# A change to a kernel

A Trainium2 kernel in raw Bass. Each change is traced through the code before it is run; then its result is given, and at the end why.

## The inputs

From the reference program:

~~~python
kernel_name = 'mk_decoder_preln_d1_seqx_r4_c10cc1'
~~~

The reference program's inputs, by name, type and shape:

~~~text
x: float32 [2, 512, 1024]
pos_BxS: int32 [2, 512]
ctx_1024: float32 [2, 1024, 256]
L0_attn_q_weight: float32 [1024, 1024]
L0_attn_q_scale: float32 [1024]
L0_attn_k_weight: float32 [256, 1024]
L0_attn_k_scale: float32 [256]
L0_attn_v_weight: float32 [256, 1024]
L0_attn_v_scale: float32 [256]
L0_attn_o_weight: float32 [1024, 1024]
L0_attn_o_scale: float32 [1024]
L0_xattn_attn_read_w: float32 [256, 3, 4]
L0_xattn_attn_read_g: float32 [768]
L0_xattn_attn_read_b: float32 [768]
L0_xattn_qkv_w: float32 [3, 256, 256]
L0_xattn_attn_wod_w: float32 [264, 256]
L0_xattn_attn_wab_w: float32 [112, 256]
L0_xattn_attn_wab_b: float32 [112]
L0_xattn_attn_du_w: float32 [256, 8]
L0_xattn_attn_du_b: float32 [256]
L0_xattn_mlp_read_w: float32 [256, 2, 4]
L0_xattn_mlp_read_g: float32 [512]
L0_xattn_mlp_read_b: float32 [512]
L0_xattn_mlp_wod_w: float32 [264, 1024]
L0_xattn_mlp_wab_w: float32 [112, 1024]
L0_xattn_mlp_wab_b: float32 [112]
L0_xattn_mlp_du_w: float32 [256, 8]
L0_xattn_mlp_du_b: float32 [256]
L0_ffn_gate: float32 [8, 16]
L0_ffn_kernel: float32 [1024, 1024]
L0_ffn_bias: float32 [1024]
L0_ffn_lora_A: float32 [16, 32, 1024]
L0_ffn_lora_B: float32 [16, 1024, 32]
L0_ffn_lora_A_shared: float32 [32, 1024]
L0_ffn_lora_B_shared: float32 [1024, 32]
~~~

## The kernel

This version passes the check below. Parts that the changes do not touch are left out, as marked.

~~~python
from contextlib import ExitStack
import numpy as np
import concourse.bass as bass
from concourse import mybir
F32 = mybir.dt.float32
F32R = mybir.dt.float32r
F16 = mybir.dt.float16
BF16 = mybir.dt.bfloat16
I32 = mybir.dt.int32
ALU = mybir.AluOpType
ACT = mybir.ActivationFunctionType
AX_X = mybir.AxisListType.X
ds = bass.ds
P = 128
B, S, D = 2, 512, 1024
T = B * S
NT = T // P
KC = D // P
QT = S // P
LN_EPS = 1e-5
A_HD, A_KV = 32, 8
A_REP = D // A_HD // A_KV
KVD = A_KV * A_HD
QKV = D + 2 * KVD
# ... lines 25 to 27 left out
NI = A_KV * B
Q_BANKS = (0, 4, 5, 7)
Q_EARLY = NI // 2
# ... lines 31 to 37 left out
X_HD = H // X_NH
HALF = X_HD // 2
# ... lines 40 to 59 left out
MAGIC = 1.5 * 2.0 ** 23
TWO_PI = 2 * np.pi
TP1 = 6.28125
TP2 = float(np.float32(np.float16(TWO_PI - TP1)))
TP3 = float(TWO_PI - TP1 - TP2)
ROPE_INV = (np.float32(1) / np.power(np.float32(10000), np.arange(HALF, dtype=np.float32) / np.float32(HALF))).astype(np.float32)
# ... lines 66 to 70 left out
N_COLS = _at
# ... lines 72 to 78 left out
def build_program(nc, d, out):
    ctx = ExitStack()
    with ctx:
# ... lines 82 to 87 left out
        psum = ctx.enter_context(nc.psum_tensor("psum", [P, 8, 512], F32))
        cols = sb("cols", [P, N_COLS])
        rows = sb("rows", [P, N_ROWS])
        ident = sb("ident", [P, P])
        minus_half = sb("minus_half", [P, 4])
# ... lines 93 to 95 left out
        pos_i = sb("pos_i", [P, NT], I32)
        pos_f = sb("pos_f", [P, NT])
# ... lines 98 to 105 left out
        attT_hi, attT_lo = (region_a[:, n * KC * T // 2:(n + 1) * KC * T // 2].bitcast(F16).rearrange("p (i s) -> p i s", s=S) for n in range(2))
        o_in_hi, o_in_lo = (x.rearrange("p (c b) s -> p c (b s)", b=B) for x in (attT_hi, attT_lo))
        kern = region_a[:, :].bitcast(F16).rearrange("p (w c n) -> p w c n", w=2, c=KC)
        x_a = region_a[:, :].rearrange("p (t n) -> p t n", t=NT)
        q_in = region_a[:, :].rearrange("p (c n) -> p c n", c=KC)
        o_in = [region_w[:, u * D:(u + 1) * D] for u in range(2)]
        _o = QKV + D
        abs_kv, abs_q, abs_o = region_w[:, _o:_o + 2 * KVD], region_w[:, _o + 2 * KVD:_o + QKV], region_w[:, _o + QKV:_o + QKV + D]
# ... lines 114 to 118 left out
        scale_v = region_p[:, _o:_o + KVD]
# ... lines 120 to 122 left out
        ang = region_p[:, _o:_o + NT * HALF].rearrange("p (t f) -> p t f", f=HALF)
        _o += NT * HALF
        trig_n, trig_r = (region_p[:, _o + n * 2 * NT * HALF:_o + (n + 1) * 2 * NT * HALF].rearrange("p (k t f) -> p k t f", k=2, f=HALF)
# ... lines 126 to 139 left out
        ve = sb("ve", [P, 2, 1])
        rstd = sb("rstd", [P, 2, 1])
# ... lines 142 to 145 left out
        mean_w = v_g[:].rearrange("p b t e -> p (b t e)")[:, 0:P]
        m_neg = sb("m_neg", [P, 3, 16])
        o_sb, den_sb, att = (region_w[:, n * S:(n + 1) * S] for n in range(3))
# ... lines 149 to 199 left out
        kv_in = region_s[:, :].rearrange("p (c n) -> p c n", c=KC)
# ... lines 201 to 208 left out
        w_st = region_w[:, 3 * S:4 * S]
# ... lines 210 to 225 left out
        def wait_weights(eng, c, o=False):
            eng.wait_ge(w_loaded[c % 2], 16 * (c // 2 + 1) + (0 if c % 2 else 32) + (64 if o else 0))
# ... lines 228 to 245 left out
        s_const = sem("const_loaded")
        block = ctx.enter_context(nc.Block())
        x_slot = [sem(f"x_slot{u}_loaded") for u in range(4)]
        w_loaded = [sem(f"w_loaded{u}") for u in range(2)]
        signs_done, abs_summed = sem("signs_done"), sem("abs_summed")
        made = sem("constants_made")
        ln_step, ln_rstd = sem("ln_step"), sem("ln_rstd")
        xn_ready = sem("xn_ready")
        xT_done, xT_hi, xT_free = sem("xT_done"), sem("xT_hi"), sem("xT_free")
        means_done, c_ready = sem("weight_means_done"), sem("scales_ready")
# ... lines 256 to 258 left out
        ang_step, trig_done = sem("ang_step"), sem("trig_done")
# ... lines 260 to 266 left out
        o_copied, den_rec, att_ready, att_hi_ready, att_lo_ready = sem("o_copied"), sem("den_rec"), sem("att_ready"), sem("att_hi_ready"), sem("att_lo_ready")
        lora_loaded, lora_mm, lora_ready, lora_stored = sem("lora_loaded"), sem("lora_mm"), sem("lora_ready"), sem("lora_stored")
        xw_loaded = sem("xw_loaded")
        op_mm, y0_ready, x1_ready = sem("op_mm"), sem("y0_ready"), sem("x1_ready")
# ... lines 271 to 284 left out
        w_moved, w_hi_ready, w_lo_ready = sem("w_moved"), sem("w_hi_ready"), sem("w_lo_ready")
# ... lines 286 to 296 left out
        def _(sp):
            def load_x(i):
                sp.dma_start(x_a[:, i, :], d["x"][i * P:(i + 1) * P, :]).then_inc(x_slot[i % 4], 16)
            def load_q(c):
                sp.wait_ge(xT_done, c + 1)
                if c >= 2:
                    wait_weights(sp, c - 2)
# ... lines 304 to 311 stand in the diff
                b, m = n // 2, n % 2
                sp.wait_ge(qk_hi, n + 1)
# ... lines 314 to 338 stand in the diff
            for n in range(2, 4):
                store_k(n)
            sp.dma_start(c_o[:], d["scale_o"]).then_inc(lora_loaded, 16)
            sp.dma_start(rows[:], d["rows"]).then_inc(w2_loaded, 16)
            q_rows = q_scr.rearrange("a g b n s -> a (g b) n s")
            def store_q(i):
                sp.wait_ge(qk_hi, i + 5)
# ... lines 346 to 351 stand in the diff
                if b < 2:
                    sp.dma_start(b_scr[b * P:(b + 1) * P, :], b_eff[:, b, :]).then_inc(lora_stored, 16)
            k_rows = k_scr.rearrange("a g b n s -> a (g b) n s")
            def load_qk(t, k):
                i, u = t * 3 + k, k % 3
                sp.wait_ge(st_mm, 16 * i + 16)
                for part in range(3):
                    sp.dma_start(k_op[u][part * A_HD:(part + 1) * A_HD, :].bitcast(F32),
                                 k_rows[part % 2, ds(i, 1)].rearrange("o n s -> (o n) s")).then_inc(qk_loaded[u], 16)
                    sp.dma_start(qa_op[u][part * A_HD:(part + 1) * A_HD].bitcast(F32),
                                 q_rows[part // 2, ds(i, 1)].rearrange("o (j e) s -> (o e) j s", j=A_REP)).then_inc(qk_loaded[u], 16)
# ... lines 363 to 367 left out
                    sp.dma_start(qa_op[u][r:r + 1].rearrange("o j n -> o (j n)").bitcast(F32), src[:].bitcast(F32)).then_inc(m_loaded[u], 16)
            sp.sem_inc(st_mm, 48)
            for i in range(Q_EARLY):
# ... lines 371 to 377 stand in the diff
            for k in range(3):
# ... lines 379 to 384 stand in the diff
                    load_max(0, 0)
                store_adapters(i - Q_EARLY)
            def load_x(i, u):
                sp.dma_start(x_in[:, u, :], d["x"][ds(i * P, P), :] if not isinstance(i, int) else d["x"][i * P:(i + 1) * P, :]).then_inc(x_slot[u], 16)
# ... lines 389 to 403 stand in the diff
            load_qk(0, 3)
            load_max(0, 2)
            store_kern(0, 1)
            load_kern(2)
            with sp.Fori(0, A_ROUNDS) as t:
                for k in (2, 3, 4):
# ... lines 410 to 412 left out
                    load_kern(t * 3 + k + 1)
                    if k == 3:
                        sp.dma_start(ctx_parts[:, ds(t, 1), :], d["ctx"].rearrange("p w k n -> p (w k) n")[:, ds(t, 1), :]).then_inc(xw_loaded, 16)
# ... lines 416 to 418 left out
            load_kern(NI - 1)
# ... lines 420 to 422 left out
            load_x(0, 0)
            load_x(1, 1)
# ... lines 425 to 517 left out
            sp.sem_inc(f_mm, 1)
# ... lines 519 to 530 left out
        def _(pool):
            pool.memset(ident[:], 0.0).then_inc(made, 1)
            pool.memset(mean_w, 1.0 / D).then_inc(made, 1)
            pool.memset(minus_half[:], -0.5).then_inc(made, 1)
# ... lines 535 to 551 stand in the diff
            pool.wait_ge(made, 9)
            def values(t, k):
# ... lines 554 to 556 left out
                pool.tensor_copy(v_g[:, k % 3].rearrange("p t e -> p (t e)").unsqueeze(1), v_steps[:, ds(i, 1), :]).then_inc(vg_ready, 1)
            def pair(t, k, n):
# ... lines 559 to 561 left out
                pool.tensor_tensor(pair_sum[:, n], prob_a[:, 2 * n], prob_a[:, 2 * n + 1], ALU.add).then_inc(pair_ready, 1)
            def split(t, k):
                i = t * 3 + k
                pool.wait_ge(att_hi_ready, i + 1)
                pool.tensor_tensor(attT_lo[:, ds(i, 1), :], att.unsqueeze(1), attT_hi[:, ds(i, 1), :], ALU.subtract).then_inc(att_lo_ready, 1)
            def step(t, k, done=3, last=False):
# ... lines 568 to 571 left out
                if done > 1:
                    split(t, k - 2)
                pair(t, k, 0)
            pool.wait_ge(qk_lo, NI + 4)
            pool.memset(den_sel, 0.0).then_inc(made, 1)
            pool.wait_ge(made, 10)
            for n in range(QT):
                pool.memset(den_sel[:, n, n * A_HD // QT:(n + 1) * A_HD // QT], 1.0).then_inc(made, 1)
                pool.tensor_tensor(spread_32[:, n, :].rearrange("p (j e) -> p j e", j=A_REP),
                                   *(ident[:, n * A_HD // QT + m:P:A_HD].unsqueeze(2).broadcast_to([P, A_REP, A_HD]) for m in range(2)),
                                   ALU.add).then_inc(made, 1)
            pool.sem_inc(att_lo_ready, 1)
            pool.sem_inc(att_ready, 1)
            pool.sem_inc(den_done, 2)
            pool.wait_ge(lora_stored, 16 * (2 * NT + 2))
            pool.wait_ge(v_ready, NT + 2)
            pool.wait_ge(means_done, 3)
# ... lines 589 to 591 left out
            with pool.Fori(0, A_ROUNDS) as t:
                for k in (2, 3, 4):
                    step(t, k)
# ... lines 595 to 602 stand in the diff
            pool.memset(v_x, 1.0).then_inc(made, 1)
            for i in range(NT):
                pool.wait_ge(l_step, 5 * i + 5)
                pool.tensor_tensor(rstds[:, i:i + 1], ves[:], minus_half[:, 0:1], ALU.pow).then_inc(l_rstd, 1)
                if i == 1:
                    pool.wait_ge(l_rstd, 2)
                    for r in (32, 96):
                        pool.memset(kr[r:r + 32, :].bitcast(F32), 1.0).then_inc(made, 1)
                    pool.wait_ge(made, 22)
                    pool.memset(x_mask, 0.0).then_inc(made, 1)
                    pool.wait_ge(made, 23)
                    pool.affine_select(out=x_mask[:, S - P:], in_=x_mask[:, S - P:], compare_op=ALU.is_ge, fill=-1e30, base=0,
                                       pattern=[[-1, P]], channel_multiplier=1).then_inc(made, 1)
                pool.wait_ge(y_step, 10 * i + 10)
                pool.tensor_tensor(rs3[:], ve3[:], minus_half[:, 0:3], ALU.pow).then_inc(y_rstd, 1)
            def split_shared():
                pool.wait_ge(xw_loaded, 16 * 7)
                pool.tensor_scalar(lora_as, lora_as, F_GAIN, None, ALU.mult).then_inc(made, 1)
                pool.wait_ge(made, 25)
                pool.tensor_copy(lora_at[:, :, 0, RANK:], lora_as).then_inc(made, 1)
                pool.wait_ge(made, 26)
                pool.tensor_tensor(lora_at[:, :, 1, RANK:], lora_as, lora_at[:, :, 0, RANK:], ALU.subtract).then_inc(made, 1)
# ... lines 625 to 640 left out
            def write(k, i, h):
# ... lines 642 to 644 left out
                pool.tensor_tensor(a3, sp_b[:, 0:H].rearrange("p (s r) -> p s r", s=HS).unsqueeze(3).broadcast_to([P, HS, RH, C - 1]),
                                   sp_b[:, H:].rearrange("p (r c) -> p r c", r=RH).unsqueeze(1).broadcast_to([P, HS, RH, C - 1]),
                                   ALU.mult).then_inc(W["da_ready"][k], 1)
                pool.wait_ge(W["abar_ready"][k], i + 1)
                pool.tensor_tensor(h_a.rearrange("p (s r c) -> p s r c", s=HS, r=RH), h3[:, :, :, 0:C - 1], a3,
                                   ALU.mult).then_inc(W["ha_ready"][k], 1)
            def round_(i, u, first, second, dense, done):
                if first:
# ... lines 653 to 656 left out
                    pool.tensor_tensor(rs3[:, 0:2], ve3[:, 0:2], minus_half[:, 0:2], ALU.pow).then_inc(y2_rstd, 1)
                if second:
                    write(1, i - 1, h_mid[1 - u])
                    pool.wait_ge(f_step, 5 * i)
                    pool.tensor_tensor(rstd[:, 0, :], ves[:], minus_half[:, 0:1], ALU.pow).then_inc(f_rstd, 1)
# ... lines 662 to 665 left out
        def _(act):
            def turned_hi(i):
                act.wait_ge(xT_done, i + 1)
                for h in range(2):
                    act.activation(xnT_hi[:, 4 * h:4 * h + 4, i * P:(i + 1) * P],
                                   psum[:, 2 * (i % 2) + h, :].rearrange("p (c n) -> p c n", c=4), ACT.Copy).then_inc(xT_hi, 1)
# ... lines 672 to 681 stand in the diff
                act.activation(stage[n][0], psum[:, 4 + n % 2, :], ACT.Identity, scale=c_k[:, n % 2:n % 2 + 1]).then_inc(qk_hi, 1)
            def q_hi(i):
                act.wait_ge(qk_mm, i + 5)
                act.wait_ge(staged_out[i % 4], K_STORED + 32 * (i // 4))
                act.activation(stage_q(i)[0], psum[:, Q_BANKS[i % 4], :], ACT.Identity, scale=c_q[:, i // 2:i // 2 + 1]).then_inc(qk_hi, 1)
            for i in range(4):
                turned_hi(i)
# ... lines 689 to 704 stand in the diff
                sign_q(c)
# ... lines 706 to 728 stand in the diff
                               psum[:, n, :].rearrange("p (c b r) -> p b c r", c=KC, b=NT), ACT.Copy).then_inc(lora_ready, 1)
            def max_hi(t, k):
# ... lines 731 to 735 left out
            for i in range(Q_EARLY, NI):
                q_hi(i)
                if i == Q_EARLY + 4:
                    max_hi(0, 0)
            act.sem_inc(pv_done, 4)
            act.sem_inc(pair_ready, 2)
# ... lines 742 to 859 left out
            def round_(i, u, first, second, dense, done):
# ... lines 861 to 883 left out
                if first:
                    act.wait_ge(y2T_mm, i + 1)
                    for n in range(4):
                        act.activation(ynT[:, n, :], psum[:, 7, n * P:(n + 1) * P], ACT.Identity,
                                       scale=cols[:, g2 + n:g2 + n + 1], bias=cols[:, b2 + n:b2 + n + 1]).then_inc(y2T_ready, 1)
# ... lines 889 to 894 left out
                    act.preload_act_table_set("natural_log_exp_and_others")
            act.preload_act_table_set("natural_log_exp_and_others")
# ... lines 897 to 925 stand in the diff
                for h in range(2):
                    dve.bn_stats(st[:, u, h, :], x_a[:, i, h * 512:(h + 1) * 512]).then_inc(ln_step, 1)
                dve.wait_ge(ln_step, 4 * i + 2)
                dve.bn_aggr(mv[:, u, :], st[:, u]).then_inc(ln_step, 1)
                dve.wait_ge(ln_step, 4 * i + 3)
                dve.tensor_scalar(ve[:, u, :], mv[:, u, 1:2], LN_EPS, None, ALU.add).then_inc(ln_step, 1)
            def apply(i):
                u = i % 2
                dve.wait_ge(ln_rstd, i + 1)
                dve.tensor_scalar(x_a[:, i, :], x_a[:, i, :], mv[:, u, 0:1], rstd[:, u, 0:1],
                                  ALU.subtract, ALU.mult).then_inc(xn_ready, 1)
            def turned_lo(i):
                for h in range(2):
                    dve.wait_ge(xT_hi, 2 * i + h + 1)
# ... lines 940 to 956 stand in the diff
                dve.scalar_tensor_tensor(stage[n][1], psum[:, 4 + n % 2, :], c_k[:, n % 2:n % 2 + 1], stage[n][0].bitcast(F32),
                                         ALU.mult, ALU.subtract).then_inc(qk_lo, 1)
            def value_rows(i):
                dve.wait_ge(v_mm, i + 1)
                dve.scalar_tensor_tensor(v_heads[:, :, i, :], psum[:, 7 - i % 2, 0:KVD].rearrange("p (g e) -> p g e", e=A_HD), V_GAIN,
                                         c_v.rearrange("p (g e) -> p g e", e=A_HD), ALU.mult, ALU.mult).then_inc(v_ready, 1)
            def q_lo(i):
                dve.wait_ge(qk_hi, i + 5)
                dve.scalar_tensor_tensor(stage_q(i)[1], psum[:, Q_BANKS[i % 4], :], c_q[:, i // 2:i // 2 + 1], stage_q(i)[0].bitcast(F32),
                                         ALU.mult, ALU.subtract).then_inc(qk_lo, 1)
            statistics(0)
            statistics(1)
            apply(0)
            for i in range(2, 4):
                statistics(i)
                apply(i - 1)
                turned_lo(i - 2)
# ... lines 974 to 1009 stand in the diff
            for i in range(Q_EARLY):
# ... lines 1011 to 1016 stand in the diff
            for m in range(2):
                for h in range(2):
                    dve.wait_ge(lora_mm, 2 * m + h + 1)
                    dve.tensor_copy(b_eff[:, m, h * 512:(h + 1) * 512], psum[:, 4 + 2 * m + h, :]).then_inc(c_ready, 1)
            for n in range(R4):
                dve.wait_ge(lora_ready, n + 1)
                dve.tensor_tensor(a_lo[:, :, :, n * R8:(n + 1) * R8], psum[:, n, :].rearrange("p (c b r) -> p b c r", c=KC, b=NT),
                                  a_hi[:, :, :, n * R8:(n + 1) * R8], ALU.subtract).then_inc(c_ready, 1)
            dve.wait_ge(means_done, 3)
            for h in range(2):
                dve.scalar_tensor_tensor(c_o[:, h * 512:(h + 1) * 512], psum[:, 5 + h, :], 1e-8, c_o[:, h * 512:(h + 1) * 512],
                                         ALU.max, ALU.mult).then_inc(c_ready, 1)
            def maximum(t, k, n):
                i = t * 3 + k
                dve.wait_ge(s_mm, 16 * i + n + 1)
                dve.tensor_reduce(m_neg[:, k % 3, n:n + 1], psum[:, 1 + (16 * k + n) % 3, :], AX_X, ALU.max, negate=True).then_inc(s_max, 1)
            def max_lo(t, k):
                i = t * 3 + k
                dve.wait_ge(m_hi_ready, i + 1)
                dve.tensor_tensor(m_lo[:], psum[0:16, 6, 0:P], m_hi[:].bitcast(F32), ALU.subtract).then_inc(m_lo_ready, 1)
            dve.wait_ge(made, 4)
            dve.tensor_reduce(den_mask, ident[:, 1:P:A_HD // QT], AX_X, ALU.add, negate=True)
            for i in range(Q_EARLY, NI):
# ... lines 1040 to 1056 left out
            def normalise(t, k):
# ... lines 1058 to 1060 left out
                dve.wait_ge(att_lo_ready, i + 1)
                dve.tensor_tensor(att, o_sb, psum[:, 7, :], ALU.mult).then_inc(att_ready, 1)
            def kern_lo(t, k):
                dve.wait_ge(w_hi_ready, t * 3 + k + 1)
                dve.scalar_tensor_tensor(w_lo, w_st, F_GAIN, w_hi, ALU.mult, ALU.subtract).then_inc(w_lo_ready, 1)
# ... lines 1066 to 1084 left out
            step(0, 1, done=1)
            with dve.Fori(0, A_ROUNDS) as t:
                for k in (2, 3, 4):
# ... lines 1088 to 1098 stand in the diff
                    dve.wait_ge(op_mm, 2 * i + h + 1)
                    if h == 0 and h_done is not None:
                        dve.wait_ge(hT_mm, h_done)
                    dve.scalar_tensor_tensor(y0[:, h * 512:(h + 1) * 512], psum[:, h, :], 1.0 / V_GAIN, c_o[:, h * 512:(h + 1) * 512],
                                             ALU.mult, ALU.mult).then_inc(y0_ready, 1)
                dve.wait_ge(y0_ready, 2 * i + 4)
                dve.wait_ge(x_slot[u], 32 + 16 * use)
                dve.tensor_tensor(x1[:, ds(i, 1), :], y0.unsqueeze(1), x_in[:, u:u + 1, :], ALU.add).then_inc(x1_ready, 1)
                wait_apart(dve, (x1_ready, i + 1))
                for h in range(2):
                    dve.bn_stats(st[:, 0, h, :], x1[:, ds(i, 1), h * 512:(h + 1) * 512]).then_inc(l_step, 1)
# ... lines 1110 to 1112 left out
                dve.tensor_copy(mvs[:, ds(2 * i, 2)], mv[:, 0, :]).then_inc(l_step, 1)
                dve.tensor_scalar(ves[:], mv[:, 0, 1:2], LN_EPS, None, ALU.add).then_inc(l_step, 1)
                dve.wait_ge(l_rstd, i + 1)
                dve.tensor_scalar(h_st, x1[:, ds(i, 1), :].rearrange("p o n -> p (o n)"), mvs[:, ds(2 * i, 1)], rstds[:, ds(i, 1)],
                                  ALU.subtract, ALU.mult).then_inc(h_ready, 1)
            def read(i):
# ... lines 1119 to 1127 left out
                dve.tensor_scalar(ve3[:], mv3[:, :, 1], LN_EPS, None, ALU.add).then_inc(y_step, 1)
                dve.wait_ge(y_rstd, i + 1)
                dve.wait_ge(rT_mm, i + 1)
                for o in range(3):
                    for h in range(2):
                        dve.tensor_scalar(yn[:, o * H + h * P:o * H + (h + 1) * P].rearrange("p (c n) -> p c n", c=4), y[h][:, :, o, :],
                                          mv3[:, o, 0:1], rs3[:, o:o + 1], ALU.subtract, ALU.mult).then_inc(yn_ready, 1)
            def rope(i):
                dve.wait_ge(qkv_mm, i + 1)
                qk = psum[:, 4, :].rearrange("p (h e f) -> p h e f", e=2, f=HALF)
                to = rot.rearrange("p (h e f) -> p h e f", e=2, f=HALF)
                other = rope_a.rearrange("p (h f) -> p h f", f=HALF)
                def angle(k):
                    return trig[:, k, ds(i, 1), :].broadcast_to([P, 2 * X_NH, HALF])
                for e in range(2):
                    dve.tensor_tensor(to[:, :, e, :], qk[:, :, e, :], angle(1), ALU.mult).then_inc(rope_step, 1)
                for e in range(2):
                    dve.tensor_tensor(other, qk[:, :, 1 - e, :], angle(0 if e else 2), ALU.mult).then_inc(rope_step, 1)
                    dve.wait_ge(rope_step, 6 * i + 9 + 2 * e)
                    dve.tensor_tensor(to[:, :, e, :], to[:, :, e, :], other, ALU.add).then_inc(rope_step, 1)
                    dve.wait_ge(rope_step, 6 * i + 10 + 2 * e)
            def split(i):
# ... lines 1150 to 1156 stand in the diff
            rope(0)
            with dve.Fori(0, NT // 2 - 1) as it:
                for u in range(2):
                    i = it * 2 + 1 + u
                    read(i)
                    split(i - 1)
                    residual(i + 1, u, it + 2, i + 1)
                    rope(i)
            def x_maximum(i, m):
# ... lines 1166 to 1168 left out
                dve.tensor_tensor_reduce(x_masked[(16 * i + m) % 3][:, 0:w], psum[:, (16 * i + m) % 3, 0:w], x_mask[:, S - w:], -1.0, 3e38,
                                         ALU.add, ALU.min, accum_out=m_neg[:, i % 3, 4 * j + qt:4 * j + qt + 1]).then_inc(xs_max, 1)
            def x_max_lo(i):
                dve.wait_ge(xm_hi, i + 1)
                dve.tensor_tensor(m_lo[:], psum[0:16, 3, 0:P], m_hi[:].bitcast(F32), ALU.subtract).then_inc(xm_lo, 1)
# ... lines 1174 to 1176 left out
            dve.wait_ge(made, 24)
# ... lines 1178 to 1180 left out
            split(NT - 2)
# ... lines 1182 to 1323 left out
        def _(pe):
            pe.sem_inc(xT_free, 4)
            pe.wait_ge(made, 4)
            def turn_x(i):
                pe.wait_ge(xn_ready, i + 1)
                pe.wait_ge(xT_free, 2 * i + 2)
                for c in range(KC):
                    mm = pe.transpose(psum[:, 2 * (i % 2) + c // 4, (c % 4) * P:(c % 4 + 1) * P], x_a[:, i, c * P:(c + 1) * P], ident[:])
                mm.then_inc(xT_done, 1)
            def project(bank, width, weights, tokens, swap=False, chunks=range(KC)):
                for c in chunks:
                    for part in range(2):
                        x = (xnT_hi, xnT_lo)[part]
                        w = weights(c)
                        mm = pe.matmul(psum[:, bank, 0:width], *((x[:, c, tokens], w) if swap else (w, x[:, c, tokens])),
                                       start=(c == 0 and part == 0), stop=(c == KC - 1 and part == 1))
# ... lines 1340 to 1345 left out
            def project_v(i):
                pe.wait_ge(v_ready, i + 1)
                if i == 1:
                    pe.wait_ge(c_ready, 2)
                project(7 - i % 2, KVD, lambda c: sign_qkv[:, c, D + KVD:QKV], slice(i * P, (i + 1) * P), swap=True).then_inc(v_mm, 1)
# ... lines 1351 to 1384 stand in the diff
                return project(Q_BANKS[u], S, lambda c: sign_qkv[:, c, ds(g * P, P)], slice(u % 2 * S, (u % 2 + 1) * S), chunks=chunks)
            for i in range(Q_EARLY):
                if i == 2:
                    pe.wait_ge(c_ready, 3)
# ... lines 1389 to 1392 left out
            pe.wait_ge(c_ready, 4)
            pe.wait_ge(qk_lo, Q_EARLY + 4)
# ... lines 1395 to 1399 left out
                    mm.then_inc(lora_mm, 1)
            for n in range(R4):
                for c in range(KC):
# ... lines 1403 to 1409 stand in the diff
            pe.wait_ge(lora_ready, R4)
            pe.wait_ge(c_ready, 4 + 4 + R4)
            pe.sem_inc(s_max, 3)
# ... lines 1413 to 1427 left out
            for i in range(Q_EARLY, NI):
                if i == Q_EARLY + 1:
                    pe.wait_ge(c_ready, 4 + 4 + R4 + 2)
# ... lines 1431 to 1434 left out
                if i == Q_EARLY + 4:
# ... lines 1436 to 1460 left out
            def denominators(t, k, n):
                i = t * 3 + k
                pe.wait_ge(pair_ready, 2 * i + n + 3)
                if n == 0:
                    pe.wait_ge(att_ready, i + 1)
                for q in range(QT):
                    for j in range(A_REP):
                        mm = pe.matmul(psum[j * 32:(j + 1) * 32, 7, 0:P], den_sel[:, q, :], pair_sum[:, n, j, q * P:(q + 1) * P],
                                       start=(n == 0 and q == 0), stop=(n == 1 and q == QT - 1))
                mm.then_inc(den_done, 1)
            def spread_inverse(t, k):
                i = t * 3 + k
                pe.wait_ge(den_rec, 3 * i + 3)
                for q in range(QT):
                    mm = pe.matmul(psum[:, 7, q * P:(q + 1) * P], spread[:, q, :], den_parts, start=True, stop=True)
                mm.then_inc(den_spread, 1)
            def step(t, k, done=3, left=2):
                for n in range(16):
# ... lines 1479 to 1483 left out
                    if n == 1 and done > 1:
                        spread_inverse(t, k - 2)
                    if n in (2, 4, 6) and done > 0:
                        values(t, k - 1, n // 2)
                    if n in (7, 10) and done > 0:
                        denominators(t, k - 1, n // 10)
# ... lines 1490 to 1495 left out
            pe.wait_ge(made, 18)
            step(0, 1, done=1)
            pe.wait_ge(made, 19)
            with pe.Fori(0, A_ROUNDS) as t:
                for k in (2, 3, 4):
                    step(t, k)
            for i in (NI - 2, NI - 1):
                step(0, i, left=NI - 1 - i)
# ... lines 1504 to 1514 stand in the diff
                for n in range(begin, end):
                    mm = pe.matmul(psum[:, h, :], (o_in_hi, o_in_lo)[n % 2][:, n // 2, ds(i * P, P)], sign_o[:, n // 2, h * 512:(h + 1) * 512],
                                   start=(n == 0), stop=(n == 2 * KC - 1))
                if end == 2 * KC:
                    mm.then_inc(op_mm, 1)
            def turn(bank, src, n, done):
# ... lines 1521 to 1526 stand in the diff
                turn(6, rot, 4, rT_mm)
            def x_score(i, m):
# ... lines 1529 to 1537 left out
            def x_round(i, first=False, last=False):
                pe.wait_ge(h_ready, i + 1)
                turn(2, h_st, KC, hT_mm)
                if not last:
                    out_proj(i + 1, 0, 0, OP_HT)
                else:
                    pe.wait_ge(y0_ready, 2 * NT + 2)
# ... lines 1545 to 1556 left out
                if not last:
                    out_proj(i + 1, 0, OP_HT)
                    out_proj(i + 1, 1, 0, OP_YN)
# ... lines 1560 to 1565 left out
                if not last:
                    out_proj(i + 1, 1, OP_YN)
# ... lines 1568 to 1574 left out
                                       start=(k == 0), stop=(k == 1))
                mm.then_inc(qkv_mm, 1)
# ... lines 1577 to 1584 stand in the diff
            x_round(NT - 1, last=True)
            def x_turn_max(i):
# ... lines 1587 to 1790 left out
~~~

## The check

Each version is built for the chip and then run in the instruction-level simulator with its race detector on. The run must end, and the outputs must be finite and agree with the reference within bounds. A version can fail by a data race, a semaphore race, a deadlock, NaN or inf, wrong values, a read of memory that it has not written, or a refusal by the build. The simulator fills memory that was never written with NaN and refuses most reads of bytes that still belong to an earlier tile.

## Change 1, to the kernel above

~~~diff
--- before.py
+++ after.py
@@ -304,8 +304,8 @@
                 sp.dma_start(q_in[:, c, :], d["w_q"][:, c, :]).then_inc(w_loaded[c % 2], 16)
             def load_o(c):
                 if c >= 2:
-                    sp.wait_ge(signs_done, 10 + 2 * (c - 1))
-                    sp.wait_ge(abs_summed, 6 + c - 2)
+                    sp.wait_ge(signs_done, 20 + 2 * (c - 1))
+                    sp.wait_ge(abs_summed, 14 + c - 2)
                 wait_weights(sp, KC - 2 + c if c < 2 else c - 2, o=c >= 2)
                 sp.dma_start(o_in[c % 2], d["w_o"][:, c, :]).then_inc(w_loaded[c % 2], 16)
             def store_k(n):
@@ -314,25 +314,23 @@
                 sp.wait_ge(qk_lo, n + 1)
                 for part in range(2):
                     sp.dma_start(k_scr[part, 4 * m:4 * m + 4, b], stage[n][part].bitcast(F32)).then_inc(staged_out[n], 16)
-            for i in range(2):
-                load_x(i)
-            sp.dma_start(pos_i[:], d["pos"]).then_inc(s_const, 16)
-            sp.dma_start(cols[:], d["cols"]).then_inc(s_const, 16)
-            sp.dma_start(scale_v, d["scale_v"]).then_inc(s_const, 16)
-            for i in range(2, 4):
+            for i in range(4):
                 load_x(i)
             for u in range(2):
                 sp.dma_start(kv_in[:, 4 * u:4 * u + 4, :], d["w_kv"][:, 4 * u:4 * u + 4, :]).then_inc(w_loaded[0], 16)
+            sp.dma_start(cols[:], d["cols"]).then_inc(s_const, 16)
+            sp.dma_start(scale_v, d["scale_v"]).then_inc(s_const, 16)
+            sp.dma_start(pos_i[:], d["pos"]).then_inc(s_const, 16)
             for i in range(4, NT):
                 sp.wait_ge(x_slot[i - 4], 16)
                 load_x(i)
             sp.wait_ge(w_loaded[0], 32)
             for c in range(4):
                 load_q(c)
-            store_k(0)
-            load_q(4)
-            store_k(1)
-            for c in range(5, KC):
+            for n in range(2):
+                load_q(4 + n)
+                store_k(n)
+            for c in range(6, KC):
                 load_q(c)
             load_o(0)
             load_o(1)
@@ -346,6 +344,9 @@
                 sp.wait_ge(qk_lo, i + 5)
                 for part in range(2):
                     sp.dma_start(q_rows[part, i], stage_q(i)[part].bitcast(F32)).then_inc(staged_out[i % 4], 16)
+            kern_in = d["kern"].rearrange("p c (h n) -> p (c h) n", h=2)
+            def load_kern(i):
+                sp.dma_start(w_st.unsqueeze(1), kern_in[:, ds(i, 1), :]).then_inc(w_moved, 16)
             def store_adapters(b):
                 for n, part in enumerate((a_hi, a_lo)):
                     sp.dma_start(a_scr[n, b], part[:, b].rearrange("p c r -> p (c r)")).then_inc(lora_stored, 16)
@@ -371,7 +372,6 @@
                 store_q(i)
                 if i + 2 < KC:
                     load_o(i + 2)
-            kern_in = d["kern"].rearrange("p c (h n) -> p (c h) n", h=2)
             sp.wait_ge(made, 8)
             for u in range(4):
                 sp.wait_ge(staged_out[u], K_STORED + 64)
@@ -379,6 +379,8 @@
                 load_qk(0, k)
             sp.wait_ge(lora_ready, R4)
             sp.wait_ge(c_ready, 4 + 4 + R4)
+            sp.wait_ge(abs_summed, 14 + KC - 1)
+            load_kern(0)
             for i in range(Q_EARLY, NI):
                 store_q(i)
                 if i == Q_EARLY + 5:
@@ -389,15 +391,12 @@
             for u in range(4):
                 sp.wait_ge(staged_out[u], K_STORED + 32 * NI // 4)
             sp.wait_ge(c_ready, 4 + 4 + R4 + 2)
-            def load_kern(i):
-                sp.dma_start(w_st.unsqueeze(1), kern_in[:, ds(i, 1), :]).then_inc(w_moved, 16)
             def store_kern(t, k):
                 i = t * 3 + k
                 wait_apart(sp, (w_lo_ready, i + 1))
                 for n, part in enumerate((w_hi, w_lo)):
                     sp.dma_start(kern_scr[n, :, ds(i, 1), :], part.unsqueeze(1)).then_inc(w_moved, 16)
             sp.wait_ge(lora_stored, 16 * (2 * NT + 2))
-            load_kern(0)
             load_max(0, 1)
             store_kern(0, 0)
             load_kern(1)
@@ -535,17 +534,20 @@
             pool.wait_ge(made, 1)
             pool.affine_select(out=ident[:], in_=ident[:], compare_op=ALU.not_equal, fill=1.0, base=0,
                                pattern=[[-1, P]], channel_multiplier=1).then_inc(made, 1)
+            def inverse_root(i):
+                u = i % 2
+                pool.wait_ge(ln_step, 4 * i + 4)
+                pool.tensor_tensor(rstd[:, u, :], ve[:, u, :], minus_half[:, 0:1], ALU.pow).then_inc(ln_rstd, 1)
+            inverse_root(0)
+            inverse_root(1)
             for u in range(2):
                 pool.memset(q_op[u][:].bitcast(F32), 0.0).then_inc(made, 1)
             pool.wait_ge(made, 6)
             for u in range(2):
                 pool.memset(k_op[u][A_MAX:A_ROWS, :].bitcast(F32), 1.0).then_inc(made, 1)
+            for i in range(2, NT):
+                inverse_root(i)
             pool.wait_ge(made, 8)
-            with pool.Fori(0, NT // 2) as it:
-                for u in range(2):
-                    i = it * 2 + u
-                    pool.wait_ge(ln_step, 4 * i + 4)
-                    pool.tensor_tensor(rstd[:, u, :], ve[:, u, :], minus_half[:, 0:1], ALU.pow).then_inc(ln_rstd, 1)
             for u in range(4):
                 pool.wait_ge(staged_out[u], K_STORED + 64)
             pool.memset(k_op[2][A_MAX:A_ROWS, :].bitcast(F32), 1.0).then_inc(made, 1)
@@ -595,8 +597,6 @@
             step(0, NI - 2)
             step(0, NI - 1, last=True)
             pair(0, NI - 1, 1)
-            split(0, NI - 2)
-            split(0, NI - 1)
             pool.wait_ge(att_lo_ready, NI + 1)
             pool.wait_ge(pv_done, 4 + QT * NI)
             pool.wait_ge(w_moved, 48 * NI)
@@ -672,10 +672,12 @@
             def sign_q(c):
                 wait_weights(act, c)
                 act.activation(sign_qkv[:, c, 0:D], q_in[:, c, :], ACT.Sign).then_inc(signs_done, 1)
+                act.wait_ge(signs_done, 4 + 2 * c + 1)
+                act.activation(q_in[:, c, :] if c else abs_q, q_in[:, c, :], ACT.Abs).then_inc(signs_done, 1)
             def sign_out(c):
                 wait_weights(act, c, o=True)
                 act.activation(sign_o[:, c, :], o_in[c % 2], ACT.Sign).then_inc(signs_done, 1)
-                act.wait_ge(signs_done, 10 + 2 * c + 1)
+                act.wait_ge(signs_done, 20 + 2 * c + 1)
                 act.activation(o_in[c % 2] if c else abs_o, o_in[c % 2], ACT.Abs).then_inc(signs_done, 1)
             def k_hi(n):
                 act.wait_ge(qk_mm, n + 1)
@@ -689,16 +691,18 @@
             act.wait_ge(w_loaded[0], 32)
             for u in range(2):
                 act.activation(sign_qkv[:, 4 * u:4 * u + 4, D:QKV], kv_in[:, 4 * u:4 * u + 4, :], ACT.Sign).then_inc(signs_done, 1)
+            for u in range(2):
+                act.wait_ge(signs_done, 1 + u)
+                act.activation(kv_in[:, 4 * u:4 * u + 4, :], kv_in[:, 4 * u:4 * u + 4, :], ACT.Abs).then_inc(signs_done, 1)
+            turned_hi(4)
             act.wait_ge(c_ready, 2)
             k_hi(0)
-            turned_hi(4)
+            turned_hi(5)
             k_hi(1)
-            turned_hi(5)
+            turned_hi(6)
             sign_q(0)
-            turned_hi(6)
-            sign_q(1)
             turned_hi(7)
-            for c in range(2, 4):
+            for c in range(1, 4):
                 sign_q(c)
             k_hi(2)
             for c in range(4, 6):
@@ -706,23 +710,23 @@
             k_hi(3)
             for c in range(6, KC):
                 sign_q(c)
-            act.wait_ge(signs_done, 10)
-            act.wait_ge(abs_summed, 6)
+            act.wait_ge(signs_done, 20)
+            act.wait_ge(abs_summed, 14)
             for n in range(R4):
                 act.dma_start(lora_in[:, R4 + n, :], d["lora_b"][n]).then_inc(lora_loaded, 16)
             act.dma_start(gate_b, d["gate_b"]).then_inc(lora_loaded, 16)
             act.dma_start(gate_a, d["gate_a"]).then_inc(lora_loaded, 16)
             for n in range(R4):
                 act.dma_start(lora_in[:, n, :], d["lora_a"][n]).then_inc(lora_loaded, 16)
+            act.wait_ge(c_ready, 3)
+            for i in range(Q_EARLY):
+                q_hi(i)
+                sign_out(i)
             act.wait_ge(trig_done, 1)
             for k in range(2):
                 act.activation(trig[:, k], trig_r[:, k], ACT.Sin).then_inc(trig_done, 1)
             act.wait_ge(trig_done, 2)
             act.activation(trig[:, 2], trig[:, 0], ACT.Copy, scale=-1.0).then_inc(trig_done, 1)
-            act.wait_ge(c_ready, 3)
-            for i in range(Q_EARLY):
-                q_hi(i)
-                sign_out(i)
             for n in range(R4):
                 act.wait_ge(lora_mm, 5 + n)
                 act.activation(a_hi[:, :, :, n * R8:(n + 1) * R8],
@@ -897,29 +901,30 @@
             run_rounds(act, round_)
         @block.vector
         def _(dve):
-            dve.wait_ge(s_const, 48)
-            dve.tensor_copy(pos_f[:], pos_i[:]).then_inc(ang_step, 1)
-            dve.wait_ge(ang_step, 1)
-            for f in range(HALF):
-                dve.tensor_scalar(ang[:, :, f], pos_f[:], float(ROPE_INV[f]), None, ALU.mult).then_inc(ang_step, 1)
-            dve.wait_ge(ang_step, 1 + HALF)
-            n_step = 1 + HALF
-            def link(ins):
-                nonlocal n_step
-                ins.then_inc(ang_step, 1)
-                n_step += 1
-                dve.wait_ge(ang_step, n_step)
-            for k in range(2):
-                n, r = trig_n[:, k], trig_r[:, k]
-                link(dve.tensor_scalar(n, ang, float(1 / TWO_PI), 0.25 * k, ALU.mult, ALU.add))
-                link(dve.tensor_scalar(n, n, MAGIC, None, ALU.add))
-                link(dve.tensor_scalar(n, n, -MAGIC, None, ALU.add))
-                link(dve.scalar_tensor_tensor(r, n, -TP1, ang, ALU.mult, ALU.add))
-                link(dve.scalar_tensor_tensor(r, n, -TP2, r, ALU.mult, ALU.add))
-                link(dve.scalar_tensor_tensor(r, n, -TP3, r, ALU.mult, ALU.add))
-                link(dve.tensor_scalar(r, r, float(k * np.pi / 2), 3.1415925, ALU.add, ALU.min))
-                link(dve.tensor_scalar(r, r, -3.1415925, None, ALU.max))
-            dve.sem_inc(trig_done, 1)
+            def angles():
+                dve.wait_ge(s_const, 48)
+                dve.tensor_copy(pos_f[:], pos_i[:]).then_inc(ang_step, 1)
+                dve.wait_ge(ang_step, 1)
+                for f in range(HALF):
+                    dve.tensor_scalar(ang[:, :, f], pos_f[:], float(ROPE_INV[f]), None, ALU.mult).then_inc(ang_step, 1)
+                dve.wait_ge(ang_step, 1 + HALF)
+                n_step = 1 + HALF
+                def link(ins):
+                    nonlocal n_step
+                    ins.then_inc(ang_step, 1)
+                    n_step += 1
+                    dve.wait_ge(ang_step, n_step)
+                for k in range(2):
+                    n, r = trig_n[:, k], trig_r[:, k]
+                    link(dve.tensor_scalar(n, ang, float(1 / TWO_PI), 0.25 * k, ALU.mult, ALU.add))
+                    link(dve.tensor_scalar(n, n, MAGIC, None, ALU.add))
+                    link(dve.tensor_scalar(n, n, -MAGIC, None, ALU.add))
+                    link(dve.scalar_tensor_tensor(r, n, -TP1, ang, ALU.mult, ALU.add))
+                    link(dve.scalar_tensor_tensor(r, n, -TP2, r, ALU.mult, ALU.add))
+                    link(dve.scalar_tensor_tensor(r, n, -TP3, r, ALU.mult, ALU.add))
+                    link(dve.tensor_scalar(r, r, float(k * np.pi / 2), 3.1415925, ALU.add, ALU.min))
+                    link(dve.tensor_scalar(r, r, -3.1415925, None, ALU.max))
+                dve.sem_inc(trig_done, 1)
             def statistics(i):
                 u = i % 2
                 dve.wait_ge(x_slot[i % 4], 16 * (i // 4 + 1))
@@ -940,17 +945,19 @@
                     dve.tensor_tensor(xnT_lo[:, 4 * h:4 * h + 4, i * P:(i + 1) * P],
                                       psum[:, 2 * (i % 2) + h, :].rearrange("p (c n) -> p c n", c=4),
                                       xnT_hi[:, 4 * h:4 * h + 4, i * P:(i + 1) * P], ALU.subtract).then_inc(xT_free, 1)
-            def add_abs(total, w):
-                dve.tensor_reduce(total, w.rearrange("p c n -> p n c"), AX_X, ALU.add, apply_absolute_value=True).then_inc(abs_summed, 1)
-            def abs_query(part):
-                if part == 0:
-                    for c in range(KC - 2, KC):
-                        wait_weights(dve, c)
-                add_abs(abs_q[:, part * 256:(part + 1) * 256], q_in[:, :, part * 256:(part + 1) * 256])
+            def abs_kv_sum(c):
+                if c > 1:
+                    dve.wait_ge(abs_summed, c - 1)
+                dve.tensor_tensor(abs_kv, kv_in[:, c, :], kv_in[:, 0, :] if c == 1 else abs_kv, ALU.add).then_inc(abs_summed, 1)
+            def abs_query(c):
+                dve.wait_ge(signs_done, 4 + 2 * c + 2)
+                if c > 1:
+                    dve.wait_ge(abs_summed, 7 + c - 1)
+                dve.tensor_tensor(abs_q, q_in[:, c, :], abs_q, ALU.add).then_inc(abs_summed, 1)
             def abs_out(c):
-                dve.wait_ge(signs_done, 10 + 2 * c + 2)
+                dve.wait_ge(signs_done, 20 + 2 * c + 2)
                 if c > 1:
-                    dve.wait_ge(abs_summed, 6 + c - 1)
+                    dve.wait_ge(abs_summed, 14 + c - 1)
                 dve.tensor_tensor(abs_o, o_in[c % 2], abs_o, ALU.add).then_inc(abs_summed, 1)
             def k_lo(n):
                 dve.wait_ge(qk_hi, n + 1)
@@ -974,36 +981,44 @@
             apply(3)
             for i in range(2, 4):
                 turned_lo(i)
-            dve.wait_ge(w_loaded[0], 32)
-            for n in range(2):
-                add_abs(abs_kv[:, n * KVD:(n + 1) * KVD], kv_in[:, :, n * KVD:(n + 1) * KVD])
             statistics(4)
+            statistics(5)
+            apply(4)
+            apply(5)
+            dve.wait_ge(signs_done, 4)
+            for c in range(1, KC):
+                abs_kv_sum(c)
+            turned_lo(4)
+            statistics(6)
+            dve.wait_ge(s_const, 48)
             dve.wait_ge(means_done, 1)
             dve.scalar_tensor_tensor(c_k[:], psum[:, 6, KVD:KVD + 2], 1e-8, cols[:, slice(*COLS["k_scale"])], ALU.max, ALU.mult).then_inc(c_ready, 1)
             dve.scalar_tensor_tensor(c_v, psum[:, 6, 0:KVD], 1e-8, scale_v, ALU.max, ALU.mult).then_inc(c_ready, 1)
-            statistics(5)
-            apply(4)
-            apply(5)
+            apply(6)
+            statistics(7)
             dve.wait_ge(c_ready, 2)
             k_lo(0)
-            statistics(6)
-            turned_lo(4)
-            apply(6)
-            statistics(7)
-            k_lo(1)
             apply(7)
             turned_lo(5)
+            k_lo(1)
+            turned_lo(6)
             value_rows(0)
             value_rows(1)
-            turned_lo(6)
+            abs_query(1)
+            turned_lo(7)
             value_rows(2)
             value_rows(3)
-            turned_lo(7)
-            for n in range(2):
-                k_lo(2 + n)
-            for n in range(4):
-                value_rows(4 + n)
-                abs_query(n)
+            for c in range(2, 4):
+                abs_query(c)
+            k_lo(2)
+            for c in range(4, 6):
+                abs_query(c)
+            k_lo(3)
+            value_rows(4)
+            for c in range(6, KC):
+                abs_query(c)
+            for i in range(5, NT):
+                value_rows(i)
             dve.wait_ge(means_done, 2)
             dve.scalar_tensor_tensor(c_q[:], psum[:, 5, 0:KC], 1e-8, cols[:, slice(*COLS["q_scale"])], ALU.max, ALU.mult).then_inc(c_ready, 1)
             dve.wait_ge(c_ready, 3)
@@ -1011,6 +1026,7 @@
                 q_lo(i)
                 if i:
                     abs_out(i)
+            angles()
             dve.wait_ge(lora_loaded, 16 * (2 * R4 + 3))
             dve.tensor_scalar(gate_a, gate_a, F_GAIN, None, ALU.mult).then_inc(c_ready, 1)
             dve.wait_ge(trig_done, 4)
@@ -1088,11 +1104,16 @@
                     step(t, k)
             for i in (NI - 2, NI - 1):
                 step(0, i, left=NI - 1 - i)
+            def split_lo(i):
+                dve.wait_ge(att_hi_ready, i + 1)
+                dve.tensor_tensor(attT_lo[:, i, :], att, attT_hi[:, i, :], ALU.subtract).then_inc(att_lo_ready, 1)
             normalise(0, NI - 2)
+            split_lo(NI - 2)
             invert(0, NI - 1)
             round_inverse(0, NI - 1)
             inverse_parts(0, NI - 1)
             normalise(0, NI - 1)
+            split_lo(NI - 1)
             dve.wait_ge(trig_done, 4)
             def residual(i, u, use, h_done):
                 for h in range(2):
@@ -1150,7 +1171,6 @@
                 dve.wait_ge(r_hi, i + 1)
                 dve.tensor_tensor(lo_st[:], psum[:, 6, :], hi_st[:].bitcast(F32), ALU.subtract).then_inc(r_lo, 1)
             dve.sem_inc(rT_mm, 1)
-            dve.sem_inc(y0_ready, 2)
             residual(0, 0, 1, None)
             read(0)
             residual(1, 1, 1, 1)
@@ -1351,34 +1371,33 @@
             pe.sem_inc(v_ready, 2)
             for i in range(4):
                 turn_x(i)
-            pe.wait_ge(abs_summed, 2)
-            pe.matmul(psum[:, 6, 0:KVD], mean_w, abs_kv[:, KVD:], start=True, stop=True)
-            for m in range(2):
-                mm = pe.matmul(psum[:, 6, KVD + m:KVD + m + 1], abs_kv[:, m * P:(m + 1) * P], mean_w[:, 0:1], start=True, stop=True)
-            mm.then_inc(means_done, 1)
             pe.wait_ge(signs_done, 2)
             pe.wait_ge(xT_free, 2 * 4 + 4)
             project_k(0)
             turn_x(4)
+            pe.wait_ge(abs_summed, 7)
+            for m in range(2):
+                pe.matmul(psum[:, 6, KVD + m:KVD + m + 1], abs_kv[:, m * P:(m + 1) * P], mean_w[:, 0:1], start=True, stop=True)
+            pe.matmul(psum[:, 6, 0:KVD], mean_w, abs_kv[:, KVD:], start=True, stop=True).then_inc(means_done, 1)
+            turn_x(5)
             project_k(1)
-            turn_x(5)
+            turn_x(6)
             project_v(0)
             project_v(1)
-            turn_x(6)
+            turn_x(7)
             project_v(2)
             project_v(3)
-            turn_x(7)
             pe.wait_ge(xT_free, 2 * NT + 4)
             for n in range(2, 4):
                 project_k(n)
             for i in range(4, NT):
                 project_v(i)
-            pe.wait_ge(abs_summed, 6)
+            pe.wait_ge(abs_summed, 14)
             pe.wait_ge(qk_lo, 4)
             for c in range(KC):
                 mm = pe.matmul(psum[:, 5, c:c + 1], abs_q[:, c * P:(c + 1) * P], mean_w[:, 0:1], start=True, stop=True)
             mm.then_inc(means_done, 1)
-            pe.wait_ge(signs_done, 2 + KC)
+            pe.wait_ge(signs_done, 20)
             def project_q(i, u, g, chunks=range(KC)):
                 if chunks[0] == 0:
                     pe.wait_ge(qk_lo, i + 1)
@@ -1403,7 +1422,7 @@
                     mm = pe.matmul(psum[:, n, c * NT * R8:(c + 1) * NT * R8], lora_in[:, n, c * P:(c + 1) * P], gate_a, start=True, stop=True)
                 mm.then_inc(lora_mm, 1)
             pe.wait_ge(c_ready, 4 + 4)
-            pe.wait_ge(abs_summed, 6 + KC - 1)
+            pe.wait_ge(abs_summed, 14 + KC - 1)
             for h in range(2):
                 mm = pe.matmul(psum[:, 5 + h, :], mean_w, abs_o[:, h * 512:(h + 1) * 512], start=True, stop=True)
             mm.then_inc(means_done, 1)
@@ -1504,11 +1523,6 @@
             spread_inverse(0, NI - 2)
             for n in range(3):
                 values(0, NI - 1, 1 + n)
-            for n in range(2):
-                denominators(0, NI - 1, n)
-            spread_inverse(0, NI - 1)
-            pe.wait_ge(att_hi_ready, NI)
-            pe.wait_ge(att_lo_ready, NI + 1)
             def out_proj(i, h, begin=0, end=2 * KC):
                 if begin == 0:
                     pe.wait_ge(y0_ready, 2 * i + 1 + h)
@@ -1521,6 +1535,16 @@
                 for c in range(n):
                     mm = pe.transpose(psum[:, bank + c // 4, (c % 4) * P:(c % 4 + 1) * P], src[:, c * P:(c + 1) * P], ident[:])
                 mm.then_inc(done, 1)
+            denominators(0, NI - 1, 0)
+            pe.wait_ge(att_hi_ready, NI - 1)
+            pe.wait_ge(att_lo_ready, NI)
+            pe.sem_inc(y0_ready, 2)
+            out_proj(0, 0)
+            denominators(0, NI - 1, 1)
+            out_proj(0, 1)
+            spread_inverse(0, NI - 1)
+            pe.wait_ge(att_hi_ready, NI)
+            pe.wait_ge(att_lo_ready, NI + 1)
             pe.wait_ge(xw_loaded, 16 * 6)
             def turn_rotated(i):
                 pe.wait_ge(rope_step, 6 * i + 12)
@@ -1577,8 +1601,6 @@
             pe.sem_inc(vx_ready, 1)
             pe.sem_inc(rope_step, 6)
             pe.sem_inc(r_lo, 1)
-            out_proj(0, 0)
-            out_proj(0, 1)
             x_round(0, first=True)
             with pe.Fori(1, NT - 1) as i:
                 x_round(i)
~~~

### Trace

1. The hunks in order.
- SP `load_o`: thresholds 20 and 14. SP loads: `s_const` loads move after kv; `load_q(5)` precedes `store_k(1)`.
- SP `load_kern(0)` moves earlier: `w_st`, `w_moved`.
- Pool: `inverse_root(0)` and `inverse_root(1)` come before the `q_op`/`k_op` memsets, the rest before `wait_ge(made, 8)`. Touched: `rstd`, `ve`, `minus_half`.
- Pool: last two `split` calls removed.
- ACT: Abs passes on kv and q, `signs_done` now 20; new order; Sin pass after the early q loop.
- DVE: `angles()` moved late; absolute sums become chained adds on `abs_summed`; new order; `split_lo` for 14 and 15; `y0_ready` increment removed.
- PE: means of kv after `turn_x(4)`; `out_proj(0, 0)` moves between the last denominators and `(0, 1)` right behind them, ahead of `spread_inverse(0, NI - 1)`, banks 0 and 1; PE increments `y0_ready`.

2. `signs_done` count. The kv signs give 1 and 2, and Abs waits `1 + u`, giving 3 and 4. `sign_q(c)` gives 4+2c+1 then 4+2c+2: c=0 gives 5, 6; c=3 gives 11, 12; c=7 gives 19, 20. Each Abs waits for its own Sign, so the in-place write follows the read. `sign_out(0)` gives 21, 22 and `sign_out(7)` gives 35, 36. All thresholds agree.

3. `abs_summed` count. `abs_kv_sum` 1..7 gives 7, with c=2 waiting 1 and c=7 waiting 6. `abs_query(1)` waits `signs_done` 8, which covers `abs_q` from Abs 0 at 6, and gives 8; c=2 waits 8; c=7 gives 14. `abs_out(1)` waits 24 and gives 15; c=7 gives 21, which is `14 + KC - 1`. `load_o(2)` waits signs 22 and sum 14; `load_o(3)` waits 24 and 15, so `abs_out(1)` has read slot 1. These close.

4. Can the new orders deadlock? PE `turn_x(4)` needs `xT_free` 10, from `turned_lo(2)`. The kv means need sum 7, which DVE makes after `apply(5)` and signs 4. `turn_x(5)` needs 12, from `turned_lo(3)`; `turn_x(6)` needs 14, from `turned_lo(4)`; `turn_x(7)` needs 16 from `turned_lo(5)` and `xn_ready` 8 from `apply(7)`, both ahead of `abs_query(1)`. That query waits ACT `sign_q(1)`, after `turned_hi(7)`. SP `load_q(5)` needs `xT_done` 6, with no dependence on `store_k(1)`. No cycle.

5. Statistics reuse. `statistics(6)` overwrites `mv[0]` after `apply(4)`, and `statistics(7)` overwrites `mv[1]` after `apply(5)`. Pool writes `rstd[0]` for tile 6 only at `ln_step` 28, after `apply(4)`. Bank 6 takes the kv means, then `project_v(1)` waits `c_ready` 2, after both mean reads. Good.

6. Pool setup: who orders the bytes read by `inverse_root(0)`? The order is `memset(ident)` to `made` 1, `memset(mean_w)` to 2, `memset(minus_half[:], -0.5)` to 3, `wait_ge(made, 1)`, affine_select to 4, then `pool.wait_ge(ln_step, 4)` and a `tensor_tensor` reading `minus_half[:, 0:1]`. The only `made` wait ahead of it is 1, which covers `ident`. The old loop stood behind `pool.wait_ge(made, 8)`, which covered 3.

7. Could `ln_step` 4 bring that order indirectly? It comes from DVE `statistics(0)`: `x_slot[0]` ≥ 16, two `bn_stats`, `bn_aggr`, add. The slot comes from SP's `load_x(0)`, with no prior wait on Pool. DVE waits on no `made` value there. PE's `made` 4 wait does not feed `statistics(0)` either. So no semaphore path runs from the `minus_half` memset to its read.

8. Does Pool issue order suffice? The Trainium skill, "GPSIMD Engine Reference", says completion gates what waits on the semaphore and does not hold back the next Pool instruction; its measured stale reads concern partitions of another core. Here each core reads its own partitions, so silicon could well be right. The check is a race detector, however, and this kernel orders even same-partition cases: `wait_ge(made, 1)` before the select on `ident`, `made` 10 after `memset(den_sel)`, `made` 23 after `memset(x_mask)`. This read lacks that edge. The finding stands as an unordered read after write.

9. `y0_ready`. PE adds 2 before `out_proj(0, 0)` and `(0, 1)`, whose waits are 1 and 2. DVE adds only after `op_mm`, then waits 4 = 2+2. Closed.

10. Operands of the early projection. `o_in` index is 2c+b; tokens 0..127 use b=0, so entries 0, 2, ..., 14. `att_hi_ready` 15 and `att_lo_ready` 16 (1 seed plus 15 splits) cover entry 14. Pool's last split, in `step(0, 15)`, is split 13. DVE `normalise(14)` waits 15, so increments stay ordered; `normalise(15)` waits 16, after `split_lo(14)`. Closed.

11. Bank 0 at `out_proj(0, 0)`. Before, PE had waited `att_hi_ready` 16, hence all of head 15's copies. Now of `att_hi_ready` it has only 15, besides `att_lo_ready` 16 and `denominators(..., 0)`. `out_proj` has no `o_copied` wait. The bank of `values` is left out, so whether head 15's output sits in bank 0 is undecided. Bank 1 held scores whose maxima were already consumed before the probabilities.

12. `load_kern(0)`. `w_st` is columns 1536..2047 of `region_w`, in `o_in[1]`; sum 21 follows `abs_out(7)`, its last read. Aliases of `w_hi` are left out. `angles()` later extends `trig_r`; DVE's `trig_done` 1 precedes ACT's Sin, and DVE's later wait of 4 matches 1+3. Aliases of `region_p` are left out too.

13. Weighing: the counters and queue orders hold. The missing edge on `minus_half` is met first, on every schedule, in the first microseconds; bank 0 is a possible second of the same kind. Values should come out right if the detector were lenient about one Pool queue. The forecast is a data race reported at `inverse_root(0)`.

Verdict before the run: it fails with a data race (chance of passing: 27 in 100).

### Result

The version failed with a data race.

~~~text
RaceCondition: Single-core race (core 0)
READ(minus_half) without proper synchronization with prior op WRITE(minus_half) which is Pool instruction #7, but this READ is only synchronized with Pool instructions through #5.
Prior Instruction I-815 :  PL Memset out=[dt.float32@minus_half_set:[[4, 128], [1, 4]]] mode=Const constant=3204448256  update:S[constants_made]++1
Current Instruction I-821 :  PL TensorTensor wait:S[ln_step]>=4 out=[dt.float32@rstd_set:[[2, 128], [1, 1]]] in=[dt.float32@ve_set:[[2, 128], [1, 1]], dt.float32@minus_half_set:[[4, 128], [1, 1]]] op=AluOpType.pow  update:S[ln_rstd]++1
~~~

## Trying a fix

Step 6 found this fault. WRITE(`minus_half`), I-815, is Pool #7; the READ in I-821 waits only for `ln_step` 4, synchronized through #5. A repair needs a `made` wait before `inverse_root(0)`; 4 counts all three memsets and the select, as PE's does.

~~~diff
--- before.py
+++ after.py
@@ -539,4 +539,5 @@
                 pool.wait_ge(ln_step, 4 * i + 4)
                 pool.tensor_tensor(rstd[:, u, :], ve[:, u, :], minus_half[:, 0:1], ALU.pow).then_inc(ln_rstd, 1)
+            pool.wait_ge(made, 4)
             inverse_root(0)
             inverse_root(1)
~~~

The four increments of `made` are all issued by Pool ahead of the new wait, so it cannot deadlock, and it orders the `minus_half` memset before every `inverse_root`. No count changes. The later waits for 6 and 8 keep their meaning. The remaining risk is a second fault hidden by this one: bank 0 at the early `out_proj(0, 0)`, or an alias of `region_p` or `region_w` among the left-out lines. Chance of passing: 73 in 100.

The patched version failed with a data race.

~~~text
RaceCondition: Serialization hazard (Pool instruction with Q7 core 0 writing SBUF partitions 96-111 then Pool instruction with Q7 core 6 writing SBUF partitions 96-111): the earlier instruction is Pool instruction #15 and engine Pool is only synchronized with Pool instructions through #13 when the current instruction issues; two Q7 cores both reading, or both writing, the same 16 SBUF partitions at the same time can corrupt data and hang the Pool engine (seen on trn2 hardware). Make the Pool engine wait for the earlier instruction's completion before it issues the current one.
Earlier instruction:
I-829 :  PL Memset out=[dt.float32@kr_set+393728:[[4096, 2], [1, 512]]] mode=Const constant=1065353216  update:S[constants_made]++1
Current instruction:
[cut]
~~~

### A second try, on top of the first

The first fault is gone; another that it hid now shows. The earlier instruction, I-829 or Pool #15, sets `k_op[1][A_MAX:A_ROWS, :]`, two rows from partition 96. Cores count from the operand's start, so core 0 writes there. The wait for `made` 6 covers Pool only through #13, the second `q_op` memset. The current instruction is cut; from the order of lines it is likely `inverse_root(2)`, whose 128-partition write of `rstd` puts core 6 on 96-111. The change set this off by placing the loop over `range(2, NT)` ahead of `pool.wait_ge(made, 8)`; the old loop stood behind it. The repair must complete both `k_op` memsets first, so that wait moves before the loop. `inverse_root(0)` and `inverse_root(1)` precede the `made` 6 wait and need nothing.

~~~diff
--- before.py
+++ after.py
@@ -547,7 +547,7 @@
             for u in range(2):
                 pool.memset(k_op[u][A_MAX:A_ROWS, :].bitcast(F32), 1.0).then_inc(made, 1)
+            pool.wait_ge(made, 8)
             for i in range(2, NT):
                 inverse_root(i)
-            pool.wait_ge(made, 8)
             for u in range(4):
                 pool.wait_ge(staged_out[u], K_STORED + 64)
~~~

Four increments precede the early roots, two come from `q_op` and two from `k_op`, so `made` reaches 8 with no other engine's help and the moved wait cannot deadlock. The later memset of `k_op[2]` waits on `staged_out`, which follows query work on all tiles and hence every `ln_rstd`, as before. The early roots keep their place. What remains is bank 0 at `out_proj(0, 0)` and the aliases in left-out lines. Chance of passing: 75 in 100.

The patched version passed the check.

The pass confirms that both waits together satisfy the check; the patched version was not run on a chip. The first patched run shows that the wait for 4 alone is not enough. The second try is wrong that `made` reaches 8 with no other engine's help: the early roots stand ahead of the `q_op` memsets and wait for `ln_step` 4 and 8 from DVE. Its conclusion holds, because `statistics(0)` and `statistics(1)` wait on nothing that Pool does. The name `inverse_root(2)` for the current instruction stays an inference, since the message is cut. The moved wait for 8 was not run alone. The patch cures both faults. It gives up the overlap of tiles 2 to 7 with the `k_op` memsets, and the wait for 4 also covers the select. The two early roots stay early.

## Why change 1 failed

Before the change, `pool.wait_ge(made, 8)` stood ahead of every `inverse_root`, and so protected both places.

For `minus_half`, the deciding rule comes from the check: Pool issue order does not order a read after a write. The Trainium skill's GPSIMD page has each core start its next instruction after finishing its own share, and names stale reads across cores. Those operands are full 128-partition tensors, so a core reads what it wrote itself; by that page's account the stale read does not arise here, and only the checker objects. No chip run shows it.

The second fault has another rule. In a Pool compute instruction the cores are counted from the start partition of the operand. A memset that starts at partition 96 and a write of all 128 partitions therefore give the same 16 partitions to different cores, whatever tensors they touch. Consecutive Pool instructions are no barrier between cores, so the earlier one must be waited for. This hazard is real on trn2.

The trace in hindsight. Steps 6 and 7 decided the first fault, and step 8 rightly separated the checker from the silicon for that read. The trace did not look at the second: step 1 lists the tiles moved ahead of `wait_ge(made, 8)`, but no step compares their partitions with those of the `k_op` memsets. Step 13 is therefore wrong that the queue orders hold, and its expectation of right values under a detector lenient about the Pool queue leaves out this hazard. Step 11 left bank 0 open because the bank of `values` is in left-out lines, and step 12 left aliases of `w_hi` and `region_p` open for the same reason. The patched version keeps all those lines unchanged and the check accepts them, so none of these is a fault for the checker; that says nothing about a chip.

To carry over. When Pool work is moved ahead of a semaphore wait, list every operand it reads, constants such as `minus_half` included, and find which remaining wait covers the completion of the instruction that wrote it, even when writer and reader share the Pool queue. Then compare start partitions with each Pool instruction not yet waited for, here the `k_op` memsets at 96: different starts can put two cores on the same 16 partitions, even in unrelated tensors.
